# A change to a kernel

A Trainium2 kernel in raw Bass. Each change is traced through the code before it is run; then its result is given, and at the end why.

## The inputs

From the reference program:

~~~python
kernel_name = 'mk_cond_seq_d1_seqx_r2_6d04ed'
~~~

The reference program's inputs, by name, type and shape:

~~~text
x: float32 [16, 512, 512]
cond_1024: float32 [16, 512]
L0_cond_ln1_w: float32 [512]
L0_cond_ln1_b: float32 [512]
L0_cond_ln2_w: float32 [512]
L0_cond_ln2_b: float32 [512]
L0_cond_wq: float32 [512, 512]
L0_cond_bq: float32 [512]
L0_cond_wk: float32 [512, 512]
L0_cond_bk: float32 [512]
L0_cond_wv: float32 [512, 512]
L0_cond_bv: float32 [512]
L0_cond_wo: float32 [512, 512]
L0_cond_bo: float32 [512]
L0_cond_wt_attn: float32 [512, 1024]
L0_cond_bt_attn: float32 [1024]
L0_cond_wt_ffn: float32 [512, 1024]
L0_cond_bt_ffn: float32 [1024]
L0_cond_w1: float32 [512, 2048]
L0_cond_b1: float32 [2048]
L0_cond_w2: float32 [2048, 512]
L0_cond_b2: float32 [512]
~~~

## The kernel

This version passes the check below. Parts that the changes do not touch are left out, as marked.

~~~python
from contextlib import ExitStack
import concourse.bass as bass
from concourse import mybir
ALU = mybir.AluOpType
ACT = mybir.ActivationFunctionType
AX = mybir.AxisListType
F32 = mybir.dt.float32
F32R = mybir.dt.float32r
P = 128
HI, LO = 0, 1
PASSES = [(HI, HI), (HI, LO), (LO, HI)]
Q_LO, Q_HI, K_HI, K_LO = range(4)
STACK_PARTS = [slice(Q_HI, K_HI + 1), slice(Q_LO, K_HI + 1, 2), slice(Q_HI, K_LO + 1, 2)]
EPS = 1e-5
DMA = 16
def r(ap):
    return ap.bitcast(F32R)
def wait(eng, sem, value):
    if isinstance(value, int) and value <= 0:
        return
    eng.wait_ge(sem, value)
def waits(eng, met, *pairs):
    for _, value in pairs:
        if not isinstance(value, int):
            eng.compute_val(value)
    eng.wait_ge(met, 1)
    for sem, value in pairs:
        wait(eng, sem, value)
def conditioned_layer(nc, x, cond, ln1_w, ln1_b, ln2_w, ln2_b, wq, bq, wk, bk, wv, bv, wo, bo,
                      wt_attn, bt_attn, wt_ffn, bt_ffn, w1, b1, w2, b2, attn_out, out):
    NB, T, D = x.shape
    F = w1.shape[1]
    HD = 32
    NH = D // HD
    TT = T // P
    KD = D // P
    KF = F // P
    HG = P // HD
    NG = NH // HG
    RING = 8
    SUB = 4
    VW = 2 * HD + 1
    SCALE = float(HD) ** -0.5
    assert TT == SUB and KD == SUB and NG == SUB and NH == 16 and T == 512 and D == 512
    VECS = [("ln1_w", ln1_w), ("ln1_b", ln1_b), ("ln2_w", ln2_w), ("ln2_b", ln2_b), ("bq", bq), ("bk", bk),
# ... lines 46 to 53 left out
    with ExitStack() as whole:
        def sb(ctx, name, shape):
            return ctx.enter_context(nc.sbuf_tensor(name, shape, F32))
        def sem(name):
            return whole.enter_context(nc.semaphore(name))
# ... lines 59 to 67 left out
        ps = [whole.enter_context(nc.psum_tensor(f"ps{i}", [P, 512], F32)) for i in range(8)]
# ... lines 69 to 80 left out
        ident_zero, ident_done, half_done = sem("ident_zero"), sem("ident_done"), sem("half_done")
        vec_turned, vec_done, cond_turned, condT_done = sem("vec_turned"), sem("vec_done"), sem("cond_turned"), sem("condT_done")
        mod_ready, mod_step, w_hi_done, w_lo_done = sem("mod_ready"), sem("mod_step"), sem("w_hi_done"), sem("w_lo_done")
        with nc.Block() as block:
            @block.sync
            def _(sp):
                for name, v in VECS:
                    n = v.shape[0] // P
                    sp.dma_start(vec_rows[col[name]:col[name] + n, :],
                                 v.rearrange("(r c) -> r c", c=P)).then_inc(vec_landed, DMA)
                sp.dma_start(cond_rows[:], cond).then_inc(cond_landed, DMA)
                for n, w in (("k", wk), ("q", wq), ("v", wv), ("o", wo)):
                    sp.dma_start(w_raw[n][:], w.rearrange("(k p) n -> p k n", p=P)).then_inc(w_landed[n], DMA)
                sp.wait_ge(w_lo_done, 4)
            @block.gpsimd
            def _(pool):
                pool.memset(ident[:], 0.0).then_inc(ident_zero, 1)
                pool.wait_ge(ident_zero, 1)
                pool.affine_select(out=ident[:], in_=ident[:], compare_op=ALU.not_equal, fill=1.0, base=0,
                                   pattern=[[-1, P]], channel_multiplier=1).then_inc(ident_done, 1)
                pool.memset(minus_half[:], -0.5).then_inc(half_done, 1)
                pool.wait_ge(half_done, 1)
            @block.tensor
            def _(pe):
                pe.wait_ge(ident_done, 1)
                pe.wait_ge(vec_landed, DMA * len(VECS))
                pe.transpose(ps[0][:, 0:n_vec], vec_rows[:], ident[0:n_vec, 0:n_vec]).then_inc(vec_turned, 1)
                pe.wait_ge(cond_landed, DMA)
                for k in range(KD):
                    last = pe.transpose(ps[1][:, k * NB:(k + 1) * NB], cond_rows[:, k * P:(k + 1) * P],
                                        ident[0:NB, 0:NB])
                last.then_inc(cond_turned, 1)
                pe.wait_ge(condT_done, 1)
                pe.wait_ge(wt_landed, 2 * DMA)
                for i in range(2):
                    for m in range(2 * KD):
                        for k in range(KD):
                            last = pe.matmul(ps[2][:, (8 * i + m) * NB:(8 * i + m + 1) * NB],
                                             wt_raw[i][:, k, m * P:(m + 1) * P], condT[:, k, :],
                                             start=(k == 0), stop=(k == KD - 1))
                last.then_inc(mod_ready, 1)
            @block.scalar
            def _(act):
                for i, w in enumerate((wt_attn, wt_ffn)):
                    act.dma_start(wt_raw[i][:], w.rearrange("(k p) n -> p k n", p=P)).then_inc(wt_landed, DMA)
                for n in ("k", "q", "v", "o"):
                    act.wait_ge(w_landed[n], DMA)
                    act.activation(r(w_at[n][:, HI]), w_raw[n][:], ACT.Copy).then_inc(w_hi_done, 1)
            @block.vector
            def _(dve):
                dve.wait_ge(vec_turned, 1)
                dve.tensor_copy(vec[:], ps[0][:, 0:n_vec]).then_inc(vec_done, 1)
                dve.wait_ge(cond_turned, 1)
                dve.tensor_copy(condT[:].rearrange("p k b -> p (k b)"), ps[1][:, 0:KD * NB]).then_inc(condT_done, 1)
                for i, n in enumerate(("k", "q", "v", "o")):
                    dve.wait_ge(w_hi_done, i + 1)
                    dve.tensor_tensor(r(w_at[n][:, LO]), w_raw[n][:], w_at[n][:, HI], ALU.subtract).then_inc(w_lo_done, 1)
                dve.wait_ge(mod_ready, 1)
                dve.wait_ge(vec_done, 1)
                step = 0
                for i, (w_c, b_c, t_c) in enumerate(((col["ln1_w"], col["ln1_b"], col["bt_attn"]),
                                                    (col["ln2_w"], col["ln2_b"], col["bt_ffn"]))):
                    for f in range(KD):
                        shift_ps = ps[2][:, (8 * i + f) * NB:(8 * i + f + 1) * NB]
                        scale_ps = ps[2][:, (8 * i + KD + f) * NB:(8 * i + KD + f + 1) * NB]
                        dve.tensor_scalar(one_plus[:], scale_ps, vec[:, t_c + KD + f:t_c + KD + f + 1], 1.0,
                                          ALU.add, ALU.add).then_inc(mod_step, 1)
                        dve.wait_ge(mod_step, step + 1)
                        dve.tensor_scalar(mod[:, i, 0, f, :], one_plus[:], vec[:, w_c + f:w_c + f + 1], None,
                                          ALU.mult).then_inc(mod_step, 1)
                        dve.tensor_scalar(shift_part[:], one_plus[:], vec[:, b_c + f:b_c + f + 1],
                                          vec[:, t_c + f:t_c + f + 1], ALU.mult, ALU.add).then_inc(mod_step, 1)
                        dve.wait_ge(mod_step, step + 3)
                        dve.tensor_tensor(mod[:, i, 1, f, :], shift_part[:], shift_ps, ALU.add).then_inc(mod_step, 1)
                        step += 4
                        dve.wait_ge(mod_step, step)
# ... lines 157 to 164 left out
        u_sb = sb(part1, "u_sb", [VW, 2, T])
        halves = sb(part1, "halves", [P, 2, 2, T])
        recip_b = sb(part1, "recip_b", [P, T])
        rows = sb(part1, "rows", [P, T])
        sums = sb(part1, "sums", [HG * 16, T // 16])
        recips = sb(part1, "recips", [HG * 16, T // 16])
# ... lines 171 to 173 left out
        y_sb = sb(part1, "y_sb", [P, 2, D])
        neg_max = sb(part1, "neg_max", [P, 2, TT, 2])
        ST, S, G, TR, U = ps[0:2], ps[2:4], ps[4:6], ps[6], ps[7]
        def whole_slot(t):
            return [SUB * t + s for s in range(SUB)]
        UNITS = [("k", 0, 2, whole_slot(0)), ("q", 0, 2, whole_slot(1)), ("v", 0, 2, whole_slot(2)),
                 ("v", 0, 3, whole_slot(3)), ("k", 0, 3, whole_slot(4)), ("q", 0, 3, whole_slot(5)),
                 ("o", -1, 0, [24, 25, 26]), ("o", -1, 1, [27, 28, 29]), ("o", -1, 2, [30, 31, 32]),
                 ("o", -1, 3, [33, 34, 35]), ("k", 1, 0, whole_slot(9)), ("q", 1, 0, whole_slot(10)),
                 ("v", 1, 0, whole_slot(11)), ("v", 1, 1, whole_slot(12)), ("k", 1, 1, whole_slot(13)),
                 ("q", 1, 1, whole_slot(14))]
        EVACUATED_AT = {i: subs[-1] + 1 for i, (_, _, _, subs) in enumerate(UNITS)}
        TURNS = sorted([(SUB * t + 1, "neg", (t + 2) // NH, (t + 2) % NH // 2) for t in range(0, NH, 2)]
                       + [(27, "x", 1, 0), (29, "x", 1, 1), (31, "x", 1, 2), (35, "x", 1, 3)])
        X_COPY_AT = {28: 0, 30: 1, 32: 2, 36: 3}
        ATTN_AT = {37: (0, 0), 49: (0, 1), 1: (-1, 2), 17: (-1, 3)}
        RECIP_AT = {23: (0, 0), 39: (0, 1), 55: (0, 2), 7: (-1, 3)}
        STACK_AT = {0: [(0, 6)], 1: [(0, 7)], 10: [(0, 8)], 11: [(0, 9)], 13: [(0, 10)], 16: [(0, 11)],
                    26: [(0, 12)], 27: [(0, 13)], 29: [(0, 14)], 32: [(0, 15)],
                    46: [(1, 0)], 47: [(1, 1)], 48: [(1, 2)], 49: [(1, 3)], 62: [(1, 4)], 63: [(1, 5)]}
        st_ready, exp_done, split_done, av_done = sem("st_ready"), sem("exp_done"), sem("split_done"), sem("av_done")
        s_ready, max_done = sem("s_ready"), sem("max_done")
        neg_turned, neg_copied = sem("neg_turned"), sem("neg_copied")
        neg_landed = [sem(f"neg_landed{i}") for i in range(2)]
        u_copied, halves_added, normed = sem("u_copied"), sem("halves_added"), sem("normed")
        halves_landed = [sem(f"halves_landed{i}") for i in range(2)]
        sum_landed = [sem(f"sum_landed{i}") for i in range(2)]
        recip_done, recip_row_landed, recip_b_landed = sem("recip_done"), sem("recip_row_landed"), sem("recip_b_landed")
        attn_hi, attn_lo = sem("attn_hi"), sem("attn_lo")
# ... lines 203 to 210 left out
        def unit_index(kind, b, n):
            if kind in "qk":
                return 2 * KD * b + 2 * n + (kind == "q")
            return 4 * b + n
        def unit_exists(live, i):
            return UNITS[i][1] in live
# ... lines 217 to 238 left out
                    if b - back < -1:
                        return freed[kind], 0
                    if not 0 <= b - back + rel < NB:
                        j -= 1
                        continue
                return freed[kind], (8 if kind == "neg" else KD) * (b - back + rel) + n + 1
        def passes(eng, one_pass):
            one_pass(-1, {1})
            one_pass(0, {0, 1})
            with eng.Fori(1, NB - 1) as b:
                one_pass(b, {-1, 0, 1})
            one_pass(NB - 1, {-1, 0})
            one_pass(NB, {-1})
        def lagging(tau, lag):
            u = tau - lag
            return (0 if u >= 0 else -1), (u % 64) // SUB, u % SUB
        ones_done = sem("ones_done")
        with nc.Block() as block:
            @block.tensor
            def _(pe):
                pe.wait_ge(ones_done, 2)
                def project(b, i, part):
                    kind, rel, n, subs = UNITS[i]
                    bank, bb = G[i % 2], b + rel
                    if part == 0:
                        wait(pe, *bank_freed(b, None, i))
                    if kind in "qk":
                        if kind == "k" and n == 0:
                            wait(pe, xn_lo, KD * bb + part + 1)
                        for j, (a, c) in enumerate(PASSES):
                            last = pe.matmul(bank[:], r(w_at[kind][:, a, part, n * P:(n + 1) * P]),
                                             r(xnT[:, c, part, :]), start=(part == 0 and j == 0),
                                             stop=(part == KD - 1 and j == 2))
                        if part == KD - 1:
                            last.then_inc(qk_ready, 1)
                    elif kind == "v":
                        half, tile = n // 2, 2 * (n % 2) + part // 2
                        o = bank[:, (part // 2) * 256:(part // 2) * 256 + 256]
                        for k in (2 * (part % 2), 2 * (part % 2) + 1):
                            for j, (a, c) in enumerate(PASSES):
                                last = pe.matmul(o, r(xnT[:, a, k, tile * P:(tile + 1) * P]),
                                                 r(w_at["v"][:, c, k, half * 256:half * 256 + 256]),
                                                 start=(k == 0 and j == 0), stop=(k == KD - 1 and j == 2))
                        if part == 3:
                            last.then_inc(v_ready, 1)
                    else:
                        for m in range(4 * part, 4 * part + 4):
                            g, j = m // 3, m % 3
                            a, c = PASSES[j]
                            if n == 0 and j == 0:
                                wait(pe, attn_lo, NG * bb + g + 1)
                            last = pe.matmul(bank[:], r(attnT[:, a, g, n * P:(n + 1) * P]),
                                             r(w_at["o"][:, c, g, :]), start=(m == 0), stop=(m == 11))
                        if part == 2:
                            last.then_inc(o_ready, 1)
                def one_pass(b, live):
                    for tau in range(64):
                        t, s = tau // SUB, tau % SUB
                        if 0 in live:
                            n = 64 * b + tau
                            wait(pe, exp_done, n - 1)
                            if s == 0 and t % 2 == 0:
                                wait(pe, neg_landed[t // 2 % 2], DMA * (4 * b + t // 4 + 1))
                            pe.matmul(ST[tau % 2][:], r(stack[0:97, t % RING, 1, s * P:(s + 1) * P]),
                                      r(stack[0:97, t % RING, 0, :]), start=True, stop=True).then_inc(st_ready, 1)
                        rel, h = (t + 4) // NH, (t + 4) % NH
                        if rel in live:
                            m = 64 * (b + rel) + SUB * h + s
                            wait(pe, max_done, m - 1)
                            if s == 0:
                                wait(pe, stack_landed[h % RING], 3 * DMA * (2 * (b + rel) + h // RING + 1))
                            pe.matmul(S[tau % 2][:], r(stack[0:96, h % RING, 0, s * P:(s + 1) * P]),
                                      r(stack[0:96, h % RING, 1, :]), start=True, stop=True).then_inc(s_ready, 1)
                        for i, (_, rel, _, subs) in enumerate(UNITS):
                            if tau in subs and rel in live:
                                project(b, i, tau - subs[0])
                        for i, (at, kind, rel, n) in enumerate(TURNS):
                            if at != tau or rel not in live:
                                continue
                            if kind == "neg":
                                wait(pe, max_done, 64 * (b + rel) + 8 * n + 8)
                                wait(pe, *turn_bank_freed(b, i))
                                for q in range(TT):
                                    last = pe.transpose(TR[0:2, q * P:(q + 1) * P], neg_max[:, n % 2, q, :], ident[:])
                                last.then_inc(neg_turned, 1)
                            else:
                                wait(pe, z_done, TT * (b + rel + 1))
                                wait(pe, *turn_bank_freed(b, i))
                                for q in range(TT):
                                    last = pe.transpose(TR[:, q * P:(q + 1) * P], xz[:, q, n * P:(n + 1) * P], ident[:])
                                last.then_inc(x_turned, 1)
                        rel, h, kt = lagging(tau, 3)
                        if rel in live:
                            n = 64 * (b + rel) + SUB * h + kt
                            wait(pe, split_done, n + 1)
                            if kt == 0:
                                wait(pe, u_copied, NH * (b + rel) + h)
                            if kt == 0 and h % 8 == 0:
                                wait(pe, v_lo, 4 * (b + rel) + 2 + h // 4)
                            pe.matmul(U[0:VW, :], r(v_op[:, kt, h, :]), r(p_hi[:, n_ring(kt), :]),
                                      start=(kt == 0), stop=False)
                            pe.matmul(U[0:VW, :], r(v_op[:, kt, h, :]), r(p_lo[:, n_ring(kt), :]),
                                      start=False, stop=(kt == TT - 1)).then_inc(av_done, 1)
                def n_ring(kt):
                    return kt
                passes(pe, one_pass)
            @block.scalar
            def _(act):
                def evacuate(b, i):
                    kind, rel, n, _ = UNITS[i]
                    bank, bb = G[i % 2], b + rel
                    if kind in "qk":
                        wait(act, qk_ready, unit_index(kind, bb, n) + 1)
                        if kind == "k":
                            for j in range(HG):
                                wait(act, stack_landed[(n + 1) % 2 * HG + j], 3 * DMA * (2 * bb + (n + 1) // 2))
                        part, bias = (K_HI, col["bk"]) if kind == "k" else (Q_HI, col["bq"])
                        act.activation(r(staging[:, part, :]), bank[:], ACT.Identity,
                                       bias=vec[:, bias + n:bias + n + 1]).then_inc(qk_hi, 1)
                    elif kind == "v":
                        wait(act, v_ready, 4 * bb + n + 1)
                        wait(act, av_done, 64 * bb - 32 if n < 2 else 64 * bb)
                        k, h = 2 * (n % 2), 8 * (n // 2)
                        act.activation(r(v_op[:, k:k + 2, h:h + 8, 0:HD]),
                                       bank[:].rearrange("p (k h e) -> p k h e", k=2, h=8), ACT.Copy).then_inc(v_hi, 1)
                    else:
                        wait(act, o_ready, 4 * bb + n + 1)
                        wait(act, y_stored[n % 2], DMA * (2 * bb + n // 2))
                        act.activation(y_sb[:, n % 2, :], bank[:], ACT.Copy).then_inc(y_copied, 1)
                def one_pass(b, live):
                    for tau in range(64):
                        t, s = tau // SUB, tau % SUB
                        if 0 in live:
                            n = 64 * b + tau
                            wait(act, st_ready, n + 1)
                            wait(act, av_done, n - 3)
                            act.activation(r(p_hi[:, tau % 4, :]), ST[tau % 2][:], ACT.Exp, scale=SCALE)
                            wait(act, split_done, n - 1)
                            act.activation(p_full[:, tau % 2, :], ST[tau % 2][:], ACT.Exp,
                                           scale=SCALE).then_inc(exp_done, 1)
                        if s == 0:
                            rel, h = (0, t - 2) if t >= 2 else (-1, t + NH - 2)
                            if rel in live:
                                bb, g = b + rel, h // HG
                                wait(act, u_copied, NH * bb + h + 1)
                                if h % HG == 0:
                                    wait(act, attn_lo, NG * bb + g - 1)
                                j = h % HG
                                for c in range(2):
                                    act.dma_start(halves[HD * j:HD * (j + 1), g % 2, c, :],
                                                  u_sb[HD * c:HD * (c + 1), h % 2, :]).then_inc(halves_landed[h % 2], DMA)
                        for at, kind, rel, n in TURNS:
                            if kind == "neg" and at + 1 == tau and rel in live:
                                bb = b + rel
                                wait(act, neg_turned, 8 * bb + n + 1)
                                wait(act, neg_landed[n % 2], DMA * (4 * bb + n // 2))
                                p0 = 64 * (n % 2)
                                act.activation(r(rows[p0:p0 + 2, :]), TR[0:2, :], ACT.Copy).then_inc(neg_copied, 1)
                        if tau in X_COPY_AT and 1 in live:
                            f, bb = X_COPY_AT[tau], b + 1
                            wait(act, x_turned, KD * bb + f + 1)
                            wait(act, xn_lo, KD * bb + f)
                            act.activation(xt[:], TR[:], ACT.Identity, bias=mod[:, 0, 1, f, bass.ds(bb, 1)],
                                           scale=mod[:, 0, 0, f, bass.ds(bb, 1)]).then_inc(xt_copied, 1)
                        for i, (_, rel, _, _) in enumerate(UNITS):
                            if EVACUATED_AT[i] == tau and rel in live:
                                evacuate(b, i)
                        if tau in ATTN_AT and ATTN_AT[tau][0] in live:
                            rel, g = ATTN_AT[tau]
                            bb = b + rel
                            wait(act, normed, NG * bb + g + 1)
                            wait(act, o_ready, 4 * bb)
                            act.activation(r(attnT[:, HI, g, :]), halves[:, g % 2, 0, :], ACT.Identity,
                                           bias=vec[:, col["bv"] + g:col["bv"] + g + 1]).then_inc(attn_hi, 1)
                        if s == 3:
                            rel, h = (0, t - 1) if t >= 1 else (-1, NH - 1)
                            if rel in live:
                                bb = b + rel
                                wait(act, av_done, 64 * bb + SUB * h + 4)
                                wait(act, halves_landed[h % 2], 2 * DMA * (8 * bb + h // 2))
                                wait(act, sum_landed[h % 2], DMA * (8 * bb + h // 2))
                                act.activation(u_sb[:, h % 2, :], U[0:VW, :], ACT.Copy).then_inc(u_copied, 1)
                passes(act, one_pass)
            @block.vector
            def _(dve):
                dve.memset(v_op[:, :, :, 2 * HD:VW], 1.0).then_inc(ones_done, 1)
                dve.memset(stack[96:97, :, 1, :], 1.0).then_inc(ones_done, 1)
                def evacuate(b, i):
                    kind, rel, n, _ = UNITS[i]
                    bank, bb = G[i % 2], b + rel
                    if kind in "qk":
                        wait(dve, qk_hi, unit_index(kind, bb, n) + 1)
                        hi, lo, bias = (K_HI, K_LO, col["bk"]) if kind == "k" else (Q_HI, Q_LO, col["bq"])
                        dve.scalar_tensor_tensor(r(staging[:, lo, :]), bank[:], vec[:, bias + n:bias + n + 1],
                                                 staging[:, hi, :], ALU.add, ALU.subtract).then_inc(qk_lo, 1)
                    elif kind == "v":
                        wait(dve, v_hi, 4 * bb + n + 1)
                        k, h = 2 * (n % 2), 8 * (n // 2)
                        dve.tensor_tensor(r(v_op[:, k:k + 2, h:h + 8, HD:2 * HD]),
                                          bank[:].rearrange("p (k h e) -> p k h e", k=2, h=8),
                                          v_op[:, k:k + 2, h:h + 8, 0:HD], ALU.subtract).then_inc(v_lo, 1)
                def one_pass(b, live):
                    for tau in range(64):
                        t, s = tau // SUB, tau % SUB
                        rel, h = (t + 4) // NH, (t + 4) % NH
                        if rel in live:
                            bb = b + rel
                            wait(dve, s_ready, 64 * bb + SUB * h + s + 1)
                            if s == 0 and h % 2 == 0:
                                wait(dve, neg_turned, 8 * bb + h // 2 - 1)
                            dve.tensor_reduce(neg_max[:, h // 2 % 2, s, h % 2:h % 2 + 1], S[tau % 2][:], AX.X,
                                              ALU.max, negate=True).then_inc(max_done, 1)
                        rel, h, kt = lagging(tau, 1)
                        if rel in live:
                            n = 64 * (b + rel) + SUB * h + kt
                            wait(dve, exp_done, n + 1)
                            dve.tensor_tensor(r(p_lo[:, kt, :]), p_full[:, kt % 2, :], p_hi[:, kt, :],
                                              ALU.subtract).then_inc(split_done, 1)
                        for i, (_, rel, _, _) in enumerate(UNITS):
                            if EVACUATED_AT[i] + 1 == tau and rel in live:
                                evacuate(b, i)
                        if 1 in live and tau in (8, 10, 12, 14):
                            i = (tau - 8) // 2
                            wait(dve, x_landed, DMA * (b + 2))
                            wait(dve, mv_done, TT * (b + 1))
                            dve.bn_stats(stats[:, i, :], xz[:, i, :]).then_inc(stats_done, 1)
                        if 1 in live and tau in (9, 11, 13, 15):
                            i = (tau - 9) // 2
                            waits(dve, half_done, (stats_done, TT * (b + 1) + i + 1),
                                  (z_done, TT * (b + 1)))
                            dve.bn_aggr(mean_var[:, i, :], stats[:, i, :]).then_inc(mv_done, 1)
                        if tau - 1 in X_COPY_AT and 1 in live:
                            f, bb = X_COPY_AT[tau - 1], b + 1
                            if f == 0:
                                wait(dve, qk_ready, 2 * KD * bb)
                                wait(dve, v_ready, 4 * bb)
                            wait(dve, xt_copied, KD * bb + f + 1)
                            dve.tensor_copy(r(xnT[:, HI, f, :]), xt[:]).then_inc(xn_hi, 1)
                            wait(dve, xn_hi, KD * bb + f + 1)
                            dve.tensor_tensor(r(xnT[:, LO, f, :]), xt[:], xnT[:, HI, f, :],
                                              ALU.subtract).then_inc(xn_lo, 1)
                        if tau in RECIP_AT and RECIP_AT[tau][0] in live:
                            rel, g = RECIP_AT[tau]
                            bb = b + rel
                            for i in range(2):
                                wait(dve, sum_landed[i], DMA * (8 * bb + 2 * g + 2))
                            wait(dve, recip_row_landed, DMA * (NG * bb + g))
                            dve.reciprocal(recips[:], sums[:]).then_inc(recip_done, 1)
                        if tau - 1 in ATTN_AT and ATTN_AT[tau - 1][0] in live:
                            rel, g = ATTN_AT[tau - 1]
                            bb = b + rel
                            wait(dve, attn_hi, NG * bb + g + 1)
                            dve.scalar_tensor_tensor(r(attnT[:, LO, g, :]), halves[:, g % 2, 0, :],
                                                     vec[:, col["bv"] + g:col["bv"] + g + 1], attnT[:, HI, g, :],
                                                     ALU.add, ALU.subtract).then_inc(attn_lo, 1)
                passes(dve, one_pass)
            @block.gpsimd
            def _(pool):
                def normalise(bb, g):
                    for i in range(2):
                        wait(pool, halves_landed[i], 2 * DMA * (8 * bb + 2 * g + 2))
                    a = halves[:, g % 2, 0, :]
                    pool.tensor_tensor(a, a, halves[:, g % 2, 1, :], ALU.add).then_inc(halves_added, 1)
                    wait(pool, halves_added, NG * bb + g + 1)
                    wait(pool, recip_b_landed, HG * DMA * (NG * bb + g + 1))
                    pool.tensor_tensor(a, a, recip_b[:], ALU.mult).then_inc(normed, 1)
                def one_pass(b, live):
                    if -1 in live:
                        normalise(b - 1, 3)
                    if 1 in live:
                        bb = b + 1
                        waits(pool, half_done, (mv_done, TT * (bb + 1)))
                        pool.tensor_scalar(neg_mean[:], mean_var[:, :, 0], -1.0, 0.0, ALU.mult, ALU.add).then_inc(moments_done, 1)
                        pool.tensor_scalar(var_eps[:], mean_var[:, :, 1], EPS, 1.0, ALU.add, ALU.mult).then_inc(moments_done, 1)
                        wait(pool, moments_done, 2 * (bb + 1))
                        pool.tensor_tensor(rstd[:], var_eps[:], minus_half[:], ALU.pow).then_inc(rstd_done, 1)
                        waits(pool, half_done, (rstd_done, bb + 1))
                        for i in range(TT):
                            pool.tensor_scalar(xz[:, i, :], xz[:, i, :], neg_mean[:, i:i + 1], rstd[:, i:i + 1],
                                               ALU.add, ALU.mult).then_inc(z_done, 1)
                    if 0 in live:
                        for g in range(3):
                            normalise(b, g)
                passes(pool, one_pass)
            @block.sync
            def _(sp):
                def one_pass(b, live):
                    for tau in range(64):
                        t, s = tau // SUB, tau % SUB
                        if tau == 0 and 1 in live:
                            waits(sp, half_done, (x_turned, KD * (b + 1)))
                            sp.dma_start(xz[:], x_v[bass.ds(b + 1, 1)].rearrange("o p t d -> (o p) t d")
                                         ).then_inc(x_landed, DMA)
                        for rel, h in STACK_AT.get(tau, ()):
                            if rel not in live:
                                continue
                            bb, g, j = b + rel, h // HG, h % HG
                            waits(sp, half_done, (qk_lo, 2 * KD * bb + 2 * g + 2),
                                  (st_ready, 64 * bb + SUB * (h - RING) + 4))
                            for i, parts in enumerate(STACK_PARTS):
                                sp.dma_start(stack[HD * i:HD * (i + 1), h % RING, :, :],
                                             staging[HD * j:HD * (j + 1), parts, :]).then_inc(stack_landed[h % RING], DMA)
                        if s == 0:
                            rel, h = (0, t - 2) if t >= 2 else (-1, t + NH - 2)
                            if rel in live:
                                bb, j = b + rel, h % HG
                                waits(sp, half_done, (u_copied, NH * bb + h + 1),
                                      (recip_done, NG * bb + h // HG))
                                sp.dma_start(sums[16 * j:16 * j + 16, :], u_sb[2 * HD:VW, h % 2, :]
                                             ).then_inc(sum_landed[h % 2], DMA)
                        for at, kind, rel, n in TURNS:
                            if kind == "neg" and at + 2 == tau and rel in live:
                                bb, p0 = b + rel, 64 * (n % 2)
                                wait(sp, neg_copied, 8 * bb + n + 1)
                                h = 2 * n % RING
                                sp.dma_start(stack[96:97, h:h + 2, 0, :], rows[p0:p0 + 2, :]
                                             ).then_inc(neg_landed[n % 2], DMA)
                        for at in (tau - 1, tau - 3):
                            if at not in RECIP_AT or RECIP_AT[at][0] not in live:
                                continue
                            rel, g = RECIP_AT[at]
                            bb = b + rel
                            if at == tau - 1:
                                waits(sp, half_done, (recip_done, NG * bb + g + 1),
                                      (recip_b_landed, HG * DMA * (NG * bb + g)))
                                sp.dma_start(rows[32:32 + HG, :], recips[:]).then_inc(recip_row_landed, DMA)
                            else:
                                waits(sp, half_done, (recip_row_landed, DMA * (NG * bb + g + 1)),
                                      (normed, NG * bb + g))
                                for j in range(HG):
                                    sp.dma_start(recip_b[HD * j:HD * (j + 1), :],
                                                 rows[32 + j:33 + j, :].unsqueeze(1).broadcast_to([1, HD, T])
                                                 ).then_inc(recip_b_landed, DMA)
                        for i, (kind, rel, n, _) in enumerate(UNITS):
                            if kind == "o" and EVACUATED_AT[i] + 1 == tau and rel in live:
                                bb = b + rel
                                waits(sp, half_done, (y_copied, 4 * bb + n + 1))
                                sp.dma_start(y_v[bass.ds(bb, 1), :, n, :].rearrange("o p d -> (o p) d"),
                                             y_sb[:, n % 2, :]).then_inc(y_stored[n % 2], DMA)
                passes(sp, one_pass)
                for i in range(2):
                    sp.wait_ge(y_stored[i], DMA * 2 * NB)
        part1.close()
        part2 = ExitStack()
# ... lines 583 to 590 left out
        PIECES = []
# ... lines 592 to 599 left out
        with nc.Block() as block:
            @block.sync
            def _(sp):
                for i, (src, _, shape) in enumerate(PIECES):
                    wait(sp, fw_lo, i - 1)
                    sp.dma_start(shape(raw[i % 2][:]), src).then_inc(fw_landed[i % 2], DMA)
            @block.scalar
            def _(act):
                for i, (_, dst, shape) in enumerate(PIECES):
                    act.wait_ge(fw_landed[i % 2], DMA * (i // 2 + 1))
                    act.activation(r(dst[HI]), shape(raw[i % 2][:]), ACT.Copy).then_inc(fw_hi, 1)
            @block.vector
            def _(dve):
                for i, (_, dst, shape) in enumerate(PIECES):
                    dve.wait_ge(fw_hi, i + 1)
                    dve.tensor_tensor(r(dst[LO]), shape(raw[i % 2][:]), dst[HI], ALU.subtract).then_inc(fw_lo, 1)
                dve.wait_ge(fw_lo, len(PIECES))
# ... lines 617 to 625 left out
        ACC, HB, TB = ps[0:4], ps[4:6], ps[6:8]
        TURN_AT = {8: 0, 9: 1, 10: 2, 11: 3}
# ... lines 628 to 632 left out
        down_done, acc_read = sem("down_done"), sem("acc_read")
        def ffn_passes(eng, one_pass):
            one_pass(-1, 1, {1})
            one_pass(0, 0, {0, 1})
            one_pass(1, 1, {-1, 0, 1})
            with eng.Fori(2, NB - 2, 2) as b:
                one_pass(b, 0, {-1, 0, 1})
                one_pass(b + 1, 1, {-1, 0, 1})
            one_pass(NB - 2, 0, {-1, 0, 1})
            one_pass(NB - 1, 1, {-1, 0})
            one_pass(NB, 0, {-1})
        with nc.Block() as block:
            @block.tensor
            def _(pe):
                def one_pass(b, par, live):
                    for c in range(KF):
                        if 0 in live:
                            wait(pe, gelu_done, KF * b + c - 1)
                            for k in range(KD):
                                if c == 0:
                                    wait(pe, fn_lo, KD * b + k + 1)
                                for j, (a, d) in enumerate(PASSES):
                                    last = pe.matmul(HB[c % 2][:], r(w1_sb[:, a, k, c * P:(c + 1) * P]),
                                                     r(fnT[:, par, d, k, :]), start=(k == 0 and j == 0),
                                                     stop=(k == KD - 1 and j == 2))
                            last.then_inc(h_ready, 1)
                        rel, cc = (0, c - 1) if c else (-1, KF - 1)
                        if rel in live:
                            bb = b + rel
                            wait(pe, hid_lo, KF * bb + cc + 1)
                            for q in range(TT):
                                if cc == 0:
                                    wait(pe, acc_read, TT * bb)
                                for j, (a, d) in enumerate(PASSES):
                                    last = pe.matmul(ACC[q][:], r(hid[:, cc % 2, a, q * P:(q + 1) * P]),
                                                     r(w2_sb[:, d, cc, :]), start=(cc == 0 and j == 0),
                                                     stop=(cc == KF - 1 and j == 2))
                            last.then_inc(down_done, 1)
                        if c in TURN_AT and 1 in live:
                            f, bb = TURN_AT[c], b + 1
                            wait(pe, fz_done, TT * (bb + 1))
                            wait(pe, ft_copied, KD * bb + f - 1)
                            for q in range(TT):
                                last = pe.transpose(TB[f % 2][:, q * P:(q + 1) * P], yz[:, q, f * P:(f + 1) * P], ident[:])
                            last.then_inc(f_turned, 1)
                ffn_passes(pe, one_pass)
            @block.scalar
            def _(act):
                def one_pass(b, par, live):
                    for c in range(KF):
                        if 0 in live:
                            wait(act, h_ready, KF * b + c + 1)
                            wait(act, hid_lo, KF * b + c - 1)
                            act.activation(hid_full[:, c % 2, :], HB[c % 2][:], ACT.Gelu,
                                           bias=vec[:, col["b1"] + c:col["b1"] + c + 1]).then_inc(gelu_done, 1)
                        if c in TURN_AT and 1 in live:
                            f, bb = TURN_AT[c], b + 1
                            wait(act, f_turned, KD * bb + f + 1)
                            wait(act, fn_lo, KD * bb + f)
                            act.activation(ft[:], TB[f % 2][:], ACT.Identity, bias=mod[:, 1, 1, f, bass.ds(bb, 1)],
                                           scale=mod[:, 1, 0, f, bass.ds(bb, 1)]).then_inc(ft_copied, 1)
                ffn_passes(act, one_pass)
            @block.vector
            def _(dve):
                def one_pass(b, par, live):
                    for c in range(KF):
                        if 0 in live:
                            wait(dve, gelu_done, KF * b + c + 1)
                            wait(dve, down_done, KF * b + c - 1)
                            dve.tensor_copy(r(hid[:, c % 2, HI, :]), hid_full[:, c % 2, :]).then_inc(hid_hi, 1)
                            wait(dve, hid_hi, KF * b + c + 1)
                            dve.tensor_tensor(r(hid[:, c % 2, LO, :]), hid_full[:, c % 2, :], hid[:, c % 2, HI, :],
                                              ALU.subtract).then_inc(hid_lo, 1)
                        if c == 0 and -1 in live:
                            wait(dve, down_done, KF * b)
                            wait(dve, b2_added, TT * b)
                            for q in range(TT):
                                dve.tensor_tensor(res[:, 1 - par, q, :], ACC[q][:], res[:, 1 - par, q, :],
                                                  ALU.add).then_inc(acc_read, 1)
                        if c in (4, 5, 6, 7) and 1 in live:
                            i, bb = c - 4, b + 1
                            wait(dve, res_done, TT * bb + i + 1)
                            wait(dve, fmv_done, TT * bb)
                            dve.bn_stats(stats[:, i, :], res[:, 1 - par, i, :]).then_inc(fstats_done, 1)
                            waits(dve, half_done, (fstats_done, TT * bb + i + 1),
                                  (fz_done, TT * bb))
                            dve.bn_aggr(mean_var[:, i, :], stats[:, i, :]).then_inc(fmv_done, 1)
                        if c in TURN_AT and 1 in live:
                            f, bb = TURN_AT[c], b + 1
                            wait(dve, ft_copied, KD * bb + f + 1)
                            wait(dve, h_ready, KF * b)
                            dve.tensor_copy(r(fnT[:, 1 - par, HI, f, :]), ft[:]).then_inc(fn_hi, 1)
                            wait(dve, fn_hi, KD * bb + f + 1)
                            dve.tensor_tensor(r(fnT[:, 1 - par, LO, f, :]), ft[:], fnT[:, 1 - par, HI, f, :],
                                              ALU.subtract).then_inc(fn_lo, 1)
                ffn_passes(dve, one_pass)
            @block.gpsimd
            def _(pool):
                pool.wait_ge(bias_landed, 2 * DMA)
                def one_pass(b, par, live):
                    if 1 not in live:
                        return
                    bb, o = b + 1, 1 - par
                    wait(pool, in_landed[o], DMA * (bb + 2 - o))
                    for i in range(TT):
                        pool.tensor_tensor(res[:, o, i, :], res[:, o, i, :], yz[:, i, :], ALU.add).then_inc(summed, 1)
                    for i in range(TT):
                        wait(pool, summed, TT * bb + i + 1)
                        pool.tensor_tensor(res[:, o, i, :], res[:, o, i, :], bo_b[:], ALU.add).then_inc(res_done, 1)
                    waits(pool, half_done, (fmv_done, TT * (bb + 1)))
                    pool.tensor_scalar(neg_mean[:], mean_var[:, :, 0], -1.0, 0.0, ALU.mult, ALU.add).then_inc(fmoments_done, 1)
                    pool.tensor_scalar(var_eps[:], mean_var[:, :, 1], EPS, 1.0, ALU.add, ALU.mult).then_inc(fmoments_done, 1)
                    wait(pool, fmoments_done, 2 * (bb + 1))
                    pool.tensor_tensor(rstd[:], var_eps[:], minus_half[:], ALU.pow).then_inc(frstd_done, 1)
                    waits(pool, half_done, (frstd_done, bb + 1))
                    for i in range(TT):
                        pool.tensor_scalar(yz[:, i, :], res[:, o, i, :], neg_mean[:, i:i + 1], rstd[:, i:i + 1],
                                           ALU.add, ALU.mult).then_inc(fz_done, 1)
                    for i in range(TT):
                        pool.tensor_tensor(res[:, o, i, :], res[:, o, i, :], b2_b[:], ALU.add).then_inc(b2_added, 1)
                ffn_passes(pool, one_pass)
            @block.sync
            def _(sp):
                sp.dma_start(bo_b[:], bo.rearrange("(a d) -> a d", a=1).partition_broadcast(P)).then_inc(bias_landed, DMA)
                sp.dma_start(b2_b[:], b2.rearrange("(a d) -> a d", a=1).partition_broadcast(P)).then_inc(bias_landed, DMA)
                def one_pass(b, par, live):
                    if -1 in live:
                        bb = b - 1
                        for q in range(TT):
                            waits(sp, half_done, (acc_read, TT * bb + q + 1))
                            sp.dma_start(out_v[bass.ds(bb, 1), :, q, :].rearrange("o p d -> (o p) d"),
                                         res[:, 1 - par, q, :]).then_inc(out_stored[1 - par], DMA)
                    if 1 in live:
                        bb, o = b + 1, 1 - par
                        waits(sp, half_done, (out_stored[o], TT * DMA // 2 * (bb - o)),
                              (f_turned, KD * bb))
                        sp.dma_start(res[:, o], x_v[bass.ds(bb, 1)].rearrange("o p t d -> (o p) t d")).then_inc(in_landed[o], DMA)
                        sp.dma_start(yz[:], y_v[bass.ds(bb, 1)].rearrange("o p t d -> (o p) t d")).then_inc(in_landed[o], DMA)
                ffn_passes(sp, one_pass)
                for i in range(2):
                    sp.wait_ge(out_stored[i], TT * DMA * NB // 2)
        part2.close()
_INS = ["x", "cond_1024"] + ["L0_cond_" + n for n in (
    "ln1_w", "ln1_b", "ln2_w", "ln2_b", "wq", "bq", "wk", "bk", "wv", "bv", "wo", "bo",
    "wt_attn", "bt_attn", "wt_ffn", "bt_ffn", "w1", "b1", "w2", "b2")]
def kernel(**inputs):
# ... lines 779 to 784 left out
    for name in _INS:
        a = _np.ascontiguousarray(inputs[name])
        arrays[f"in_{name}_dram"] = a
        args.append(nc.dram_tensor(f"in_{name}_dram", a.shape, _mybir.dt.from_np(a.dtype), kind="ExternalInput").ap())
    shape = arrays["in_x_dram"].shape
    args.append(nc.dram_tensor("attn_out_dram", shape, _mybir.dt.float32, kind="Internal").ap())
    args.append(nc.dram_tensor("out_0_dram", shape, _mybir.dt.float32, kind="ExternalOutput").ap())
# ... lines 792 to 795 left out
~~~

## The check

Each version is built for the chip and then run in the instruction-level simulator with its race detector on. The run must end, and the outputs must be finite and agree with the reference within bounds. A version can fail by a data race, a semaphore race, a deadlock, NaN or inf, wrong values, a read of memory that it has not written, or a refusal by the build. The simulator fills memory that was never written with NaN and refuses most reads of bytes that still belong to an earlier tile.

## Change 1, to the kernel above

~~~diff
--- before.py
+++ after.py
@@ -180,17 +180,19 @@
                  ("v", 0, 3, whole_slot(3)), ("k", 0, 3, whole_slot(4)), ("q", 0, 3, whole_slot(5)),
                  ("o", -1, 0, [24, 25, 26]), ("o", -1, 1, [27, 28, 29]), ("o", -1, 2, [30, 31, 32]),
                  ("o", -1, 3, [33, 34, 35]), ("k", 1, 0, whole_slot(9)), ("q", 1, 0, whole_slot(10)),
-                 ("v", 1, 0, whole_slot(11)), ("v", 1, 1, whole_slot(12)), ("k", 1, 1, whole_slot(13)),
-                 ("q", 1, 1, whole_slot(14))]
+                 ("v", 1, 0, whole_slot(11)), ("k", 1, 1, whole_slot(12)), ("q", 1, 1, whole_slot(13)),
+                 ("v", 1, 1, [56, 58, 60, 62])]
         EVACUATED_AT = {i: subs[-1] + 1 for i, (_, _, _, subs) in enumerate(UNITS)}
+        EVACUATED_AT[13] = 53
         TURNS = sorted([(SUB * t + 1, "neg", (t + 2) // NH, (t + 2) % NH // 2) for t in range(0, NH, 2)]
                        + [(27, "x", 1, 0), (29, "x", 1, 1), (31, "x", 1, 2), (35, "x", 1, 3)])
         X_COPY_AT = {28: 0, 30: 1, 32: 2, 36: 3}
         ATTN_AT = {37: (0, 0), 49: (0, 1), 1: (-1, 2), 17: (-1, 3)}
         RECIP_AT = {23: (0, 0), 39: (0, 1), 55: (0, 2), 7: (-1, 3)}
-        STACK_AT = {0: [(0, 6)], 1: [(0, 7)], 10: [(0, 8)], 11: [(0, 9)], 13: [(0, 10)], 16: [(0, 11)],
+        STACK_AT = {0: [(0, 7)], 10: [(0, 8)], 11: [(0, 9)], 13: [(0, 10)], 16: [(0, 11)],
                     26: [(0, 12)], 27: [(0, 13)], 29: [(0, 14)], 32: [(0, 15)],
-                    46: [(1, 0)], 47: [(1, 1)], 48: [(1, 2)], 49: [(1, 3)], 62: [(1, 4)], 63: [(1, 5)]}
+                    45: [(1, 0)], 47: [(1, 1)], 48: [(1, 2)], 49: [(1, 3)],
+                    57: [(1, 4)], 58: [(1, 5)], 60: [(1, 6)]}
         st_ready, exp_done, split_done, av_done = sem("st_ready"), sem("exp_done"), sem("split_done"), sem("av_done")
         s_ready, max_done = sem("s_ready"), sem("max_done")
         neg_turned, neg_copied = sem("neg_turned"), sem("neg_copied")
@@ -245,7 +247,8 @@
         def passes(eng, one_pass):
             one_pass(-1, {1})
             one_pass(0, {0, 1})
-            with eng.Fori(1, NB - 1) as b:
+            one_pass(1, {-1, 0, 1})
+            with eng.Fori(2, NB - 1) as b:
                 one_pass(b, {-1, 0, 1})
             one_pass(NB - 1, {-1, 0})
             one_pass(NB, {-1})
@@ -311,7 +314,7 @@
                                       r(stack[0:96, h % RING, 1, :]), start=True, stop=True).then_inc(s_ready, 1)
                         for i, (_, rel, _, subs) in enumerate(UNITS):
                             if tau in subs and rel in live:
-                                project(b, i, tau - subs[0])
+                                project(b, i, subs.index(tau))
                         for i, (at, kind, rel, n) in enumerate(TURNS):
                             if at != tau or rel not in live:
                                 continue
@@ -368,6 +371,14 @@
                 def one_pass(b, live):
                     for tau in range(64):
                         t, s = tau // SUB, tau % SUB
+                        if s == 3:
+                            rel, h = (0, t - 1) if t >= 1 else (-1, NH - 1)
+                            if rel in live:
+                                bb = b + rel
+                                wait(act, av_done, 64 * bb + SUB * h + 4)
+                                wait(act, halves_landed[h % 2], 2 * DMA * (8 * bb + h // 2))
+                                wait(act, sum_landed[h % 2], DMA * (8 * bb + h // 2))
+                                act.activation(u_sb[:, h % 2, :], U[0:VW, :], ACT.Copy).then_inc(u_copied, 1)
                         if 0 in live:
                             n = 64 * b + tau
                             wait(act, st_ready, n + 1)
@@ -410,14 +421,6 @@
                             wait(act, o_ready, 4 * bb)
                             act.activation(r(attnT[:, HI, g, :]), halves[:, g % 2, 0, :], ACT.Identity,
                                            bias=vec[:, col["bv"] + g:col["bv"] + g + 1]).then_inc(attn_hi, 1)
-                        if s == 3:
-                            rel, h = (0, t - 1) if t >= 1 else (-1, NH - 1)
-                            if rel in live:
-                                bb = b + rel
-                                wait(act, av_done, 64 * bb + SUB * h + 4)
-                                wait(act, halves_landed[h % 2], 2 * DMA * (8 * bb + h // 2))
-                                wait(act, sum_landed[h % 2], DMA * (8 * bb + h // 2))
-                                act.activation(u_sb[:, h % 2, :], U[0:VW, :], ACT.Copy).then_inc(u_copied, 1)
                 passes(act, one_pass)
             @block.vector
             def _(dve):
@@ -440,6 +443,9 @@
                 def one_pass(b, live):
                     for tau in range(64):
                         t, s = tau // SUB, tau % SUB
+                        for i, (_, rel, _, _) in enumerate(UNITS):
+                            if EVACUATED_AT[i] + 1 == tau and rel in live:
+                                evacuate(b, i)
                         rel, h = (t + 4) // NH, (t + 4) % NH
                         if rel in live:
                             bb = b + rel
@@ -454,9 +460,6 @@
                             wait(dve, exp_done, n + 1)
                             dve.tensor_tensor(r(p_lo[:, kt, :]), p_full[:, kt % 2, :], p_hi[:, kt, :],
                                               ALU.subtract).then_inc(split_done, 1)
-                        for i, (_, rel, _, _) in enumerate(UNITS):
-                            if EVACUATED_AT[i] + 1 == tau and rel in live:
-                                evacuate(b, i)
                         if 1 in live and tau in (8, 10, 12, 14):
                             i = (tau - 8) // 2
                             wait(dve, x_landed, DMA * (b + 2))
@@ -495,6 +498,13 @@
             @block.gpsimd
             def _(pool):
                 def normalise(bb, g):
+                    wait(pool, recip_done, NG * bb + g + 1)
+                    pool.dma_start(rows[32:32 + HG, :], recips[:]).then_inc(recip_row_landed, DMA)
+                    wait(pool, recip_row_landed, DMA * (NG * bb + g + 1))
+                    for j in range(HG):
+                        pool.dma_start(recip_b[HD * j:HD * (j + 1), :],
+                                       rows[32 + j:33 + j, :].unsqueeze(1).broadcast_to([1, HD, T])
+                                       ).then_inc(recip_b_landed, DMA)
                     for i in range(2):
                         wait(pool, halves_landed[i], 2 * DMA * (8 * bb + 2 * g + 2))
                     a = halves[:, g % 2, 0, :]
@@ -553,22 +563,6 @@
                                 h = 2 * n % RING
                                 sp.dma_start(stack[96:97, h:h + 2, 0, :], rows[p0:p0 + 2, :]
                                              ).then_inc(neg_landed[n % 2], DMA)
-                        for at in (tau - 1, tau - 3):
-                            if at not in RECIP_AT or RECIP_AT[at][0] not in live:
-                                continue
-                            rel, g = RECIP_AT[at]
-                            bb = b + rel
-                            if at == tau - 1:
-                                waits(sp, half_done, (recip_done, NG * bb + g + 1),
-                                      (recip_b_landed, HG * DMA * (NG * bb + g)))
-                                sp.dma_start(rows[32:32 + HG, :], recips[:]).then_inc(recip_row_landed, DMA)
-                            else:
-                                waits(sp, half_done, (recip_row_landed, DMA * (NG * bb + g + 1)),
-                                      (normed, NG * bb + g))
-                                for j in range(HG):
-                                    sp.dma_start(recip_b[HD * j:HD * (j + 1), :],
-                                                 rows[32 + j:33 + j, :].unsqueeze(1).broadcast_to([1, HD, T])
-                                                 ).then_inc(recip_b_landed, DMA)
                         for i, (kind, rel, n, _) in enumerate(UNITS):
                             if kind == "o" and EVACUATED_AT[i] + 1 == tau and rel in live:
                                 bb = b + rel
~~~

### Trace

1. Hunks in order.
 - `UNITS`: index 13 becomes k(1,1) at 48..51, 14 becomes q(1,1) at 52..55, 15 becomes v(1,1) at [56, 58, 60, 62]. Touches banks G[1], G[0], G[1].
 - `EVACUATED_AT[13] = 53` overrides 52.
 - `STACK_AT`: head 6 moves to the previous pass at 60, (1,0) to 45, (1,4) to 57, (1,5) to 58.
 - `passes`: pass 1 is unrolled and `Fori` starts at 2.
 - PE `project` takes `subs.index(tau)`.
 - ACT: the `u_sb` copy moves to the top of a tau.
 - DVE: the `evacuate` loop moves to the top of a tau.
 - Pool: `normalise` issues the `rows` and `recip_b` DMAs. SP loses those DMAs and their waits.

2. Unit parts. `subs.index(tau)` gives 0..3 for [56, 58, 60, 62], and for contiguous lists it equals the old `tau - subs[0]`. For v(1,1), n = 1: part 0 at 56 uses tile 2 and k = 0,1; part 3 at 62 uses tile 3 and k = 2,3, then increments `v_ready`. All k steps are covered. The lists and the indexing agree.

3. Staging and stack order. q(1,0), unit 11, is evacuated by ACT at 44 and by DVE at 45. SP at 45 waits for `qk_lo` 2*KD*bb + 2, so head 0 gets finished staging bytes. k(1,1) on ACT at 53 waits `stack_landed[0..3]` at 3*DMA*(2*bb + 1), which covers heads 0..3 before staging K_HI is overwritten. DVE then follows `qk_hi`. Heads 4, 5, 6 at 57, 58, 60 wait for `qk_lo` 8*bb + 4, which q(1,1) supplies on DVE at 57. Slots 4..6 wait for `st_ready` 64*bb + 4*(h - 8) + 4, so the earlier head has been read. This part is ordered.

4. G banks. Unit 14 reuses G[0] after unit 12, and unit 15 reuses G[1] after unit 13. `bank_freed` is partly left out, so its exact values are not judged here. By the tables, unit 12 is finished on DVE at 49 before PE needs it at 52, and unit 13 at 54 before 56.

5. Evacuation times. `EVACUATED_AT = {i: subs[-1] + 1 ...}` gives 40 for unit 10, 44 for 11, 48 for 12, 53 for 13 by override, 56 for 14, and 62 + 1 = 63 for 15. ACT tests `EVACUATED_AT[i] == tau`, and 63 lies in `range(64)`, so v_hi is produced. DVE tests `EVACUATED_AT[i] + 1 == tau`. For unit 15 that is 64, while `for tau in range(64)` ends at 63. Does any other branch catch it? The next pass restarts at tau 0 and compares 0 with 64, and the DVE loop has no wrap, unlike `lagging`. `v_lo` is incremented only in the v branch of `evacuate`. Thus DVE never writes the LO half for v(1,1) and never increments `v_lo` for it.
 In the old table the last unit ended at 59, with ACT at 60 and DVE at 61.

6. Who waits on `v_lo`? PE has `if kt == 0 and h % 8 == 0: wait(pe, v_lo, 4 * (b + rel) + 2 + h // 4)`. The first such wait is in pass 0 at tau 3: `lagging(3, 3)` gives rel 0, h 0, kt 0, and the value is 4*0 + 2 + 0 = 2.
 Increments by then: in pass -1 (live {1}), unit 12, v n = 0, does one on DVE at tau 49; unit 15 does none. The count is 1.
 The next source is unit 2, v(0,2), with subs 8..11, ACT 12, DVE 13. Its matmuls come on PE in pass 0 at tau 8, after the wait at tau 3 in the same PE program. Unit 3 is later still.
 So PE waits for a value that needs a later PE instruction. `wait_ge` at 2 never passes.

7. Can anything stop the run before that point? In pass -1 PE computes S for heads 0..3 at taus 48..63, each after `stack_landed`, and DVE reduces them into `neg_max`. The neg turn at tau 57 waits for `max_done` 8. ACT copies to `rows[0:2]` and SP sends the stack row to `neg_landed[0]`. At pass 0 tau 0, PE waits for `neg_landed[0]` at DMA, which that chain supplies. PE then issues ST for taus 0..3, with `exp_done` reaching the small values needed. PE therefore arrives at the wait of step 6.
 Then ACT and DVE run on until their `st_ready` and `s_ready` waits starve, and SP and Pool starve behind them.

8. Pool hunk. The removed SP waits are `recip_b_landed` before `rows` is rewritten and `normed` before `recip_b` is rewritten. The new DMA waits `recip_done` for g + 1. Is the multiply of group g done by then? DVE issues reciprocal g + 1 (39, 55, 7, 23) after its ATTN step for g (38, 50, 2, 18), which waits `attn_hi`, and ACT raised that after `normed` for g. The chain carries the lost wait, and `normed` itself follows `recip_b_landed`. Rows 32..35 are disjoint from the neg rows 0..1 and 64..65. DVE's `recip_row_landed` wait still guards `recips`. The Trainium skill's DMA page says full completion counts are what order data, and Pool waits for full multiples of 16. No fault here.

9. ACT move. At s == 3 the copy for head t - 1 waits `av_done` 64*bb + 4h + 4. PE issues that matmul at tau 4h + 6, one tau before ACT's 4h + 7, and it needs exponentials only through 4h + 3. The exp moved after the copy is not needed by it, so no cycle arises. DVE's early evacuation needs `qk_hi` or `v_hi` from ACT one tau earlier, which ACT can reach without the DVE work of the current tau.

10. The unrolled pass 1 repeats the body with a constant b and changes no counts.

11. Weighing: the missing DVE step for unit 15 is fixed by the Python tables, so it holds on every schedule. It leaves `v_lo` at 1 when PE needs 2 in pass 0, and no printed line compensates. The other hunks close. The forecast is a hang in the first attention part.

Verdict before the run: it deadlocks (chance of passing: 3 in 100).

### Result

The version deadlocked.

~~~text
DeadlockException: Deadlock detected!
simulate(): machine quiescent with 23 timeline(s) still parked — deadlock:
  core 0 I-3898: parked on SemWait { wait: SyncWait { sync_type: semaphore, id: 118, ant_name: Some("st_ready"), wait_mode: sem_ge_imm, wait_value: Some(5), wait_reg: None }, receive_overhead_ns: 4 }
  core 0 I-461: parked on SemWait { wait: SyncWait { sync_type: semaphore, id: 163, ant_name: Some("v_lo"), wait_mode: sem_ge_imm, wait_value: Some(2), wait_reg: None }, receive_overhead_ns: 29 }
  core 0 I-6452: parked on SemWait { wait: SyncWait { sync_type: semaphore, id: 122, ant_name: Some("s_ready"), wait_mode: sem_ge_imm, wait_value: Some(21), wait_reg: None }, receive_overhead_ns: 7 }
[cut]
~~~

## Trying a fix

Steps 5 and 6 found this: the park on `v_lo` at 2 is the PE wait traced there; `st_ready` 5 and `s_ready` 21 starve behind it. A repair must place unit 15's DVE evacuation inside tau 63; its last sub at 61 supplies that.

~~~diff
--- before.py
+++ after.py
@@ -182,5 +182,5 @@
                  ("o", -1, 3, [33, 34, 35]), ("k", 1, 0, whole_slot(9)), ("q", 1, 0, whole_slot(10)),
                  ("v", 1, 0, whole_slot(11)), ("k", 1, 1, whole_slot(12)), ("q", 1, 1, whole_slot(13)),
-                 ("v", 1, 1, [56, 58, 60, 62])]
+                 ("v", 1, 1, [56, 58, 60, 61])]
         EVACUATED_AT = {i: subs[-1] + 1 for i, (_, _, _, subs) in enumerate(UNITS)}
         EVACUATED_AT[13] = 53
~~~

Part 3 now runs at tau 61, ACT evacuates at 62 and DVE at 63, so `v_lo` reaches 2 before PE's wait at tau 3 of pass 0. PE at 61 needs no later ACT or DVE work, and unit 13 frees G[1] before 56. The later passes, the left-out `bank_freed` body and the moved Pool DMAs remain the risk, since the hang stopped the run before most of them. Chance of passing: 85 in 100.

The patched version passed the check.

The run confirms that the parts [56, 58, 60, 61] end the hang and that the outputs agree; the patched version was not run on a chip. The patch cures the fault, since DVE now writes the LO half. It gives up only the free tau between the last two parts. The change's other hunks passed only together, so none is proven alone. The try says that a repair must place that DVE evacuation inside tau 63, which is too strict: running it at tau 0 of the next pass, with the batch index shifted to match, would also come before PE's wait at tau 3. That variant was not run.

## Why change 1 failed

A wait that no reachable increment satisfies never ends. The rule comes from the code: the increment is attached to an instruction that the Python tables never emit. Before the change, the last slot of every unit left DVE's offset of two taus inside `range(64)`. The chip was not run, but the Trainium skill's page on debugging hangs lists unsatisfiable semaphore waits as a usual cause, so a chip would hang too.

The trace in hindsight. Steps 5 and 6 decided it. Step 7's forecast holds for ACT and DVE, whose parked waits are printed; the printed lines of the message do not show SP and Pool.

Step 9 says of the head's last matmul "it needs exponentials only through 4h + 3". That holds for its own `split_done` wait. PE, in order at tau 4h + 6, first waits `exp_done` 64*b + 4h + 5, thus through 4h + 4. ACT has issued through 4h + 6 before the moved copy, so the closure stands.

Step 4 left `bank_freed` unjudged, and step 7 passed over `turn_bank_freed`. The message shows that PE reached the `v_lo` wait. The patched version keeps the Pool, ACT and DVE moves and passes, which settles those doubts for the simulator, for the hunks together.

To carry over. When a unit in an unrolled slot schedule is moved later, add each engine's offset to its last slot and check that the result still lies inside that engine's loop or is picked up by the next pass, since an equality test past the end silently drops the work and its semaphore increment.
